# A change to a kernel

A Trainium2 kernel in raw Bass. Each change is traced through the code before it is run; then its result is given, and at the end why.

## The inputs

The reference program's inputs, by name, type and shape:

~~~text
x: float32 [4, 256, 128]
ctx_1024: float32 [4, 64, 128]
mask_BxSxS2_ik0: int32 [4, 256, 64]
mask_SxS2_fk0: float32 [256, 64]
L0_xattn_W_kv: float32 [128, 256]
L0_xattn_b_kv: float32 [256]
L0_xattn_W_q: float32 [128, 128]
L0_xattn_b_q: float32 [128]
L0_xattn_W_o: float32 [128, 128]
L0_xattn_b_o: float32 [128]
L0_ffn_centroids: float32 [16, 128]
L0_ffn_expert_biases: float32 [16]
L0_ffn_Wr: float32 [16, 128, 128]
L0_ffn_br: float32 [16, 128]
L0_ffn_Ws: float32 [2, 128, 128]
L0_ffn_bs: float32 [2, 128]
L1_xattn_ln_gamma: float32 [128]
L1_xattn_ln_beta: float32 [128]
L1_xattn_w_q: float32 [128, 1024]
L1_xattn_w_kv: float32 [128, 2048]
L1_xattn_w_out: float32 [1024, 128]
L1_xattn_b_out: float32 [128]
L1_xattn_gate: float32 [1]
L1_ffn_gate_w: float32 [128, 32]
L1_ffn_shared_gate_w: float32 [128, 256]
L1_ffn_shared_up_w: float32 [128, 256]
L1_ffn_shared_down_w: float32 [256, 128]
L1_ffn_routed_gate_w: float32 [32, 128, 256]
L1_ffn_routed_up_w: float32 [32, 128, 256]
L1_ffn_routed_down_w: float32 [32, 256, 128]
L2_xattn_wq: float32 [128, 128]
L2_xattn_bq: float32 [128]
L2_xattn_wk: float32 [128, 128]
L2_xattn_bk: float32 [128]
L2_xattn_wv: float32 [128, 128]
L2_xattn_bv: float32 [128]
L2_xattn_wo: float32 [128, 128]
L2_xattn_bo: float32 [128]
L2_ffn_g1: float32 [128]
L2_ffn_g2: float32 [128]
L2_ffn_Wq: float32 [128, 128]
L2_ffn_Wkc: float32 [32, 128]
L2_ffn_Wvc: float32 [32, 128]
L2_ffn_Wo: float32 [128, 128]
L2_ffn_Wr: float32 [8, 128]
L2_ffn_expert_bias: float32 [8]
L2_ffn_sW1: float32 [128, 128]
L2_ffn_sW2: float32 [128, 128]
L2_ffn_sW3: float32 [128, 128]
L2_ffn_eW1: float32 [8, 128, 128]
L2_ffn_eW2: float32 [8, 128, 128]
L2_ffn_eW3: float32 [8, 128, 128]
L3_xattn_Wq: float32 [128, 128]
L3_xattn_Wkv: float32 [256, 128]
L3_xattn_Wout: float32 [128, 128]
L3_ffn_centroids: float32 [8, 128]
L3_ffn_ln_g: float32 [8, 128]
L3_ffn_ln_b: float32 [8, 128]
L3_ffn_w1: float32 [8, 128, 512]
L3_ffn_b1: float32 [8, 512]
L3_ffn_w2: float32 [8, 512, 128]
L3_ffn_b2: float32 [8, 128]
~~~

## The kernel

This version passes the check below. Parts that the changes do not touch are left out, as marked.

~~~python
from contextlib import ExitStack
import numpy as np
import concourse.bass as bass
from concourse import mybir
F32 = mybir.dt.float32
BF16 = mybir.dt.bfloat16
I32 = mybir.dt.int32
U32 = mybir.dt.uint32
ALU = mybir.AluOpType
ACT = mybir.ActivationFunctionType
X = mybir.AxisListType.X
P = 128
B, S, D = 4, 256, 128
SC = 64
TILES = B * S // P
H = 16
# ... lines 17 to 22 stand in the diff
LN = (1.0, E5)
LN_LN = (1.0 + E5, E5 * E5)
LN_RMS = (1.0 + E6, E6 * E5)
CONSTS = [("ident", 128), ("count_ge", 128), ("ones", 128), ("headmask16", 16), ("headmask4", 4), ("headmask2", 2), ("pairmask", 2),
          ("cosq", 256), ("sinq", 256), ("rot", 128), ("expdesc", 32), ("token_at", 8), ("tile_end", 7),
          ("expert_at", 32), ("step_at", 40), ("neghalf", 8)]
PATTERNS = [("i64rep", 512), ("neghead16", 1024), ("neghead4", 1024), ("neghead8", 512)]
L0A = [("a0wk", 128), ("a0wv", 128), ("a0wq", 128), ("a0wo", 128), ("a0bv", 128), ("a0bo", 128),
       ("a0bk", 1), ("a0bq", 1)]
# ... lines 32 to 48 left out
    return sum(n for _, n in group)
class Signal:
    def __init__(self, handle):
        self.handle, self.done = handle, 0
class Program:
    def __init__(self, nc, ctx, dram):
        self.nc, self.ctx, self.dram, self.signals = nc, ctx, dram, {}
# ... lines 56 to 63 left out
        for name, group in GROUPS:
# ... lines 65 to 73 left out
            at = 0
# ... lines 75 to 82 left out
        self.ctxT = sb("ctxT", 512)
        self.small = sb("small", 2048)
# ... lines 85 to 92 left out
        self.ps = ctx.enter_context(nc.psum_tensor("ps", [P, 8, BANK], F32))
# ... lines 94 to 96 left out
    def sig(self, name):
        if name not in self.signals:
            self.signals[name] = Signal(self.ctx.enter_context(self.nc.semaphore(name)))
        return self.signals[name]
    def tiles(self, t):
        return t[:, 0:1024].rearrange("p (t d) -> p t d", d=P)
def start_loads(k):
    with k.nc.Block() as block:
        @block.sync
        def _(sp):
            order = dict(k.loads)
            sp.dma_start(order["consts"], k.dram["consts"]).then_inc(k.load_sem["consts"], 16)
            sp.dma_start(order["patterns"], k.dram["patterns"]).then_inc(k.load_sem["patterns"], 16)
            sp.dma_start(k.x[:, :], k.dram["x"]).then_inc(k.load_sem["x"], 16)
            sp.dma_start(k.ctxn[:, :], k.dram["ctx"]).then_inc(k.load_sem["ctx"], 16)
            sp.dma_start(order["l0a"], k.dram["l0a"]).then_inc(k.load_sem["l0a"], 16)
            sp.dma_start(k.maskT0[0:SC, :], k.dram["mask0"]).then_inc(k.load_sem["mask"], 16)
            for half in range(2):
                sp.dma_start(k.maskT3[half * SC:(half + 1) * SC, :], k.dram["mask3"]).then_inc(k.load_sem["mask"], 16)
            for name in ("l0f", "l1a", "l1s"):
                sp.dma_start(order[name], k.dram[name]).then_inc(k.load_sem[name], 16)
            sp.dma_start(k.wmoe[:, 0:EARLY], k.dram["moe1"][:, 0:EARLY]).then_inc(k.load_sem["moe1"], 16)
def constants(k):
    c = k.c
    cast, split, turned = k.sig("cast"), k.sig("split"), k.sig("turned")
    with k.nc.Block() as block:
        @block.vector
        def _(dve):
# ... lines 125 to 133 left out
            rest = k.small[:, 0:256]
# ... lines 135 to 138 left out
            dve.tensor_tensor(rest, k.maskT3, k.mb3[:, 256:512], ALU.subtract).then_inc(split.handle, 1)
# ... lines 140 to 145 left out
        def _(pe):
            pe.wait_ge(k.load_sem["consts"], 16)
            pe.wait_ge(k.load_sem["ctx"], 16)
            for i in range(2):
                pe.transpose(k.ps[:, 0, i * P:(i + 1) * P], k.ctxn[:, i * P:(i + 1) * P],
                             c["ident"]).then_inc(turned.handle, 1)
        @block.scalar
        def _(act):
            act.wait_ge(turned.handle, turned.done + 2)
            v = k.ctxT[:, :].rearrange("p (b two s) -> p b two s", b=B, two=2)
            for i in range(2):
                act.activation(v[:, :, i, :], k.ps[:, 0, 0:256].rearrange("p (b s) -> p b s", b=B), ACT.Copy)
    split.done += 3
    turned.done += 2
def norm_turn(k, outs, turned_src=0, scale=None, bias=None, eps=1e-5, turn_it=True):
# ... lines 161 to 168 left out
    order = [turned_src] + [o for o in range(n) if o != turned_src]
    src = k.tiles(outs[turned_src][0])
    with k.nc.Block() as block:
# ... lines 172 to 196 left out
        def _(pool):
            pool.wait_ge(var.handle, var.done + n)
            half = k.c["neghalf"][:, 0:1].to_broadcast([P, 8 * n])
            pool.tensor_tensor(k.small[:, 96:96 + 8 * n], k.small[:, 64:64 + 8 * n], half, ALU.pow).then_inc(rstd.handle, 1)
        if turn_it:
            @block.tensor
            def _(pe):
                for t in range(TILES):
                    pe.wait_ge(normed.handle, normed.done + t + 1)
                    pe.transpose(k.ps[:, t // 4, (t % 4) * P:(t % 4 + 1) * P], src[:, t, :],
                                 k.c["ident"]).then_inc(turned.handle, 1)
            @block.scalar
            def _(act):
                act.wait_ge(turned.handle, turned.done + 4)
                if scale is None:
                    act.activation(k.xnT[:, 0:512], k.ps[:, 0, :], ACT.Copy)
                else:
                    act.activation(k.xnT[:, 0:512], k.ps[:, 0, :], ACT.Identity, scale=scale,
                                   bias=bias if bias is not None else 0.0)
# ... lines 216 to 222 left out
def rms_turn(k, src, gain, eps):
    step, rstd, normed, turned = k.sig("rms_step"), k.sig("ln_rstd"), k.sig("normed"), k.sig("turned")
    ms, ve, rs = k.small[:, 48:56], k.small[:, 64:72], k.small[:, 72:80]
    sq, dst = k.tiles(k.work), k.tiles(k.xn)
    s3 = k.tiles(src)
    with k.nc.Block() as block:
        @block.vector
        def _(dve):
            dve.tensor_tensor(sq, s3, s3, ALU.mult).then_inc(step.handle, 1)
            dve.wait_ge(step.handle, step.done + 1)
            dve.tensor_reduce(ms, sq, X, ALU.add).then_inc(step.handle, 1)
            dve.wait_ge(step.handle, step.done + 2)
            dve.tensor_scalar(ve, ms, 1.0 / D, eps, ALU.mult, ALU.add).then_inc(step.handle, 1)
            dve.wait_ge(rstd.handle, rstd.done + 1)
            for t in range(TILES):
                dve.tensor_scalar(dst[:, t, :], s3[:, t, :], rs[:, t:t + 1], None, ALU.mult).then_inc(normed.handle, 1)
# ... lines 239 to 241 left out
        def _(pool):
            pool.wait_ge(step.handle, step.done + 3)
            pool.tensor_tensor(rs, ve, k.c["neghalf"], ALU.pow).then_inc(rstd.handle, 1)
        @block.tensor
        def _(pe):
            for t in range(TILES):
                pe.wait_ge(normed.handle, normed.done + t + 1)
                pe.transpose(k.ps[:, t // 4, (t % 4) * P:(t % 4 + 1) * P], dst[:, t, :],
                             k.c["ident"]).then_inc(turned.handle, 1)
        @block.scalar
        def _(act):
            act.wait_ge(turned.handle, turned.done + 4)
            act.activation(k.xnT[:, 0:512], k.ps[:, 0, :], ACT.Identity, scale=gain)
# ... lines 255 to 263 left out
        def _(pe):
            for t in range(TILES):
                pe.transpose(k.ps[:, t // 4, (t % 4) * P:(t % 4 + 1) * P], s3[:, t, :],
                             k.c["ident"]).then_inc(turned.handle, 1)
        @block.scalar
        def _(act):
            act.wait_ge(turned.handle, turned.done + 4)
            act.activation(dst[:, 0:512], k.ps[:, 0, :], ACT.Copy)
        @block.vector
        def _(dve):
            dve.wait_ge(turned.handle, turned.done + 8)
            dve.tensor_copy(dst[:, 512:1024], k.ps[:, 1, :])
# ... lines 276 to 279 left out
class Core:
    def __init__(self, k, heads, hd, keys):
        self.heads, self.hd, self.keys = heads, hd, keys
        self.ct = heads * keys // P
        self.groups = heads * hd // P
        self.cols = self.ct * P
        w, at = k.work, 0
# ... lines 287 to 291 left out
        self.stacked = hd == 8
# ... lines 293 to 297 left out
        else:
# ... lines 299 to 301 left out
            self.kblk = take(B * self.cols).rearrange("p (b n) -> p b n", b=B)
        self.probs = take(2 * self.ct * 256).rearrange("p (r j n) -> p r j n", r=2, j=self.ct)
        if keys == SC:
            self.v = take(B * self.ct * 2 * (hd + 1)).rearrange("p (b j c) -> p b j c", b=B, j=self.ct)
        else:
            self.v = take(TILES * (hd + 1)).rearrange("p (t c) -> p t c", t=TILES)
        self.ot = k.small[:, 1024:1024 + 2 * self.groups * P if self.groups == 1 else 2048]
        self.otw = self.groups * P
        free = self.probs.rearrange("p r j n -> p (r j n)")
# ... lines 311 to 321 stand in the diff
        return self.kblk.rearrange("p b (g h s) -> p b g h s", g=self.groups, s=self.keys)
def cut_in_parts(dve, src, parts, rest, cut):
    dve.tensor_copy(parts[:, 0], src).then_inc(cut.handle, 1)
    dve.wait_ge(cut.handle, cut.done + 1)
    dve.tensor_tensor(rest, src, parts[:, 0], ALU.subtract).then_inc(cut.handle, 1)
    dve.wait_ge(cut.handle, cut.done + 2)
# ... lines 328 to 398 stand in the diff
                sin = c["sinq"][:, None, 0:SC].to_broadcast([P, B, SC])
                cos = c["cosq"][:, None, 0:SC].to_broadcast([P, B, SC])
                dve.wait_ge(rot.handle, rot.done + 1)
                dve.tensor_tensor(tmp, k.ps[:, 1, 0:256].rearrange("p (b s) -> p b s", b=B), sin, ALU.mult)
# ... lines 403 to 446 stand in the diff
    g = a.groups
    halves = [[a.raw[:, h * 512:(h + 1) * 512].rearrange("p (b s) -> p b s", s=S) if rope
               else a.qT[:, 2 * h:2 * h + 2, i, :] for h in range(2)] for i in range(g)]
    with k.nc.Block() as block:
        @block.tensor
        def _(pe):
            for i in range(g):
                for h in range(2):
                    pe.matmul(k.ps[:, 2 * i + h, :], wq[:, i * P:(i + 1) * P], k.xnT[:, h * 512:(h + 1) * 512],
                              start=True, stop=True).then_inc(proj.handle, 1)
            if rope:
                for h in range(2):
                    pe.wait_ge(kept.handle, kept.done + h + 1)
                    pe.matmul(k.ps[:, 4 + h, :], c["rot"], a.raw[:, h * 512:(h + 1) * 512],
                              start=True, stop=True).then_inc(rot.handle, 1)
        @block.scalar
        def _(act):
            for i in range(g):
                for h in range(2):
                    act.wait_ge(proj.handle, proj.done + 2 * i + h + 1)
                    act.activation(halves[i][h], k.ps[:, 2 * i + h, :].rearrange("p (b s) -> p b s", s=S), ACT.Identity,
                                   bias=bq if bq is not None else 0.0).then_inc(kept.handle, 1)
        if row is not None:
            @block.gpsimd
            def _(pool):
                add_row(k, pool, k.x, row)
        if rope:
            @block.vector
            def _(dve):
                sin = c["sinq"][:, None, :].to_broadcast([P, 2, S])
                cos = c["cosq"][:, None, :].to_broadcast([P, 2, S])
                tmp = k.small[:, 0:512].rearrange("p (b s) -> p b s", s=S)
                for h in range(2):
                    q = a.qT[:, 2 * h:2 * h + 2, 0, :]
                    r = a.raw[:, h * 512:(h + 1) * 512].rearrange("p (b s) -> p b s", s=S)
                    dve.wait_ge(kept.handle, kept.done + h + 1)
                    dve.tensor_tensor(q, r, cos, ALU.mult)
                    dve.wait_ge(rot.handle, rot.done + h + 1)
                    if h:
                        dve.wait_ge(step.handle, step.done + 2 * h)
                    dve.tensor_tensor(tmp, k.ps[:, 4 + h, :].rearrange("p (b s) -> p b s", s=S), sin,
                                      ALU.mult).then_inc(step.handle, 1)
                    dve.wait_ge(step.handle, step.done + 2 * h + 1)
                    dve.tensor_tensor(q, q, tmp, ALU.add).then_inc(step.handle, 1)
    proj.done += 2 * g
    kept.done += 2 * g
# ... lines 493 to 505 stand in the diff
            for h in range(2):
                pe.matmul(k.ps[:, h, :], wq, k.xnT[:, h * 512:(h + 1) * 512], start=True,
                          stop=True).then_inc(proj.handle, 1)
# ... lines 509 to 515 stand in the diff
                act.wait_ge(proj.handle, proj.done + h + 1)
                act.activation(raw[h], k.ps[:, h, :], ACT.Identity,
                               bias=bq if bq is not None else 0.0).then_inc(kept.handle, 1)
                if not rope:
                    act.activation(parts[h][:, 0], k.ps[:, h, :], ACT.Identity,
                                   bias=bq if bq is not None else 0.0).then_inc(first.handle, 1)
            for h in range(2):
                if rope:
# ... lines 524 to 534 stand in the diff
            cos = c["cosq"][:, None, :].to_broadcast([P, 2, S])
            tmp = k.small[:, 0:512].rearrange("p (b s) -> p b s", s=S)
            for h in range(2):
                if rope:
                    q = raw[h].rearrange("p (b s) -> p b s", s=S)
                    dve.wait_ge(rot.handle, rot.done + h + 1)
# ... lines 541 to 568 stand in the diff
        rot.done += 2
        step.done += 4
def attend(k, a, mask, scale, wo, dst):
# ... lines 572 to 578 stand in the diff
    with nc.Block() as block:
# ... lines 580 to 588 stand in the diff
                for n in range(banks):
                    out = k.ps[:, banks * (t % slots) + n, :]
                    if a.stacked:
                        for m, (by_key, ident) in enumerate(mask):
                            pe.matmul(out, by_key(t // 2, t % 2 * P, P), ident, start=m == 0, stop=False)
                        for j in range(4 * n, 4 * n + 4):
                            ins = pe.matmul(out[:, j % 4 * P:(j % 4 + 1) * P], a.qst[0:STACK, t // 2, j, tok],
                                            a.kst[0:STACK, t // 2, j * P:(j + 1) * P], start=not mask, stop=not mask or j % 4 == 3)
# ... lines 597 to 603 left out
                ins.then_inc(scored.handle, 1)
        @block.vector
        def _(dve):
            for t in range(TILES):
                dve.wait_ge(scored.handle, scored.done + t + 1)
                b0 = banks * (t % slots)
                dve.tensor_reduce(mx3[:, t, :], k.ps[:, b0:b0 + banks, :].rearrange("p b (h s) -> p (b h) s", s=a.keys),
                                  X, ALU.max).then_inc(topped.handle, 1)
# ... lines 612 to 619 stand in the diff
    mT = k.mT[0:3 * heads, :]
    psb = k.ps[:, 0:2, :].rearrange("p b n -> p (b n)").bitcast(BF16)
    with nc.Block() as block:
        @block.vector
        def _(dve):
            dve.tensor_copy(parts[:, :, 0, :], mx3).then_inc(step.handle, 1)
            dve.wait_ge(step.handle, step.done + 1)
            dve.tensor_tensor(rest, mx3, parts[:, :, 0, :], ALU.subtract).then_inc(step.handle, 1)
            dve.wait_ge(step.handle, step.done + 2)
            dve.tensor_copy(parts[:, :, 1, :], rest).then_inc(step.handle, 1)
            dve.wait_ge(step.handle, step.done + 3)
            dve.tensor_tensor(parts[:, :, 2, :], rest, parts[:, :, 1, :], ALU.subtract).then_inc(step.handle, 1)
# ... lines 632 to 634 left out
        def _(pe):
            pe.wait_ge(step.handle, step.done + 4)
            for t in range(TILES):
                pe.transpose(psb[0:3 * heads, t * P:(t + 1) * P], parts[:, t].rearrange("p q h -> p (q h)"),
                             k.identb[:, :]).then_inc(turned.handle, 1)
# ... lines 640 to 653 left out
    with nc.Block() as block:
# ... lines 655 to 705 left out
        def _(dve):
            rec = k.small[:, 256:256 + 2 * heads]
            for t in range(TILES):
# ... lines 709 to 720 left out
                for n_, (pa, pr, po, shape) in enumerate(parts_):
                    dve.reciprocal(pr, pa[:, :, hd:hd + 1]).then_inc(recipd.handle, 1)
# ... lines 723 to 730 left out
    kept, out_made, added = k.sig("ot_kept"), k.sig("wo_made"), k.sig("wo_added")
# ... lines 732 to 753 left out
        def _(act):
            for t in range(TILES):
                act.wait_ge(turned.handle, turned.done + t + 1)
                if t >= 2:
                    act.wait_ge(out_made.handle, out_made.done + t - 1)
                act.activation(a.ot[:, (t % 2) * a.otw:(t % 2 + 1) * a.otw], k.ps[:, t % 2, 0:a.otw],
                               ACT.Copy).then_inc(kept.handle, 1)
        @block.vector
        def _(dve):
            for t in range(TILES):
                dve.wait_ge(out_made.handle, out_made.done + t + 1)
                dve.tensor_tensor(d3[:, t, :], k.ps[:, 2 + t % 2, 0:P], d3[:, t, :], ALU.add).then_inc(added.handle, 1)
# ... lines 766 to 787 left out
        def _(pe):
            for t in range(TILES):
                ins = pe.matmul(k.ps[:, 0, t * e:(t + 1) * e], k.xnT[:, t * P:(t + 1) * P], w, start=True, stop=True)
            ins.then_inc(made.handle, 1)
        @block.scalar
        def _(act):
            act.wait_ge(made.handle, made.done + 1)
            act.activation(dst, k.ps[:, 0, 0:TILES * e], ACT.Copy)
    made.done += 1
def softmax_top2(k, lg, e, bias, hot1, hot2, p1, p2, scratch):
    step, expd = k.sig("gate_step"), k.sig("gate_exp")
    v = lg.rearrange("p (t e) -> p t e", e=e)
    shape = [P, TILES, e]
    tmp, rest = scratch[:, 0:8], scratch[:, 8:8 + TILES * e].rearrange("p (t e) -> p t e", e=e)
# ... lines 802 to 823 left out
        def _(act):
            act.wait_ge(step.handle, n0 + 3)
            act.activation(lg, lg, ACT.Exp).then_inc(expd.handle, 1)
    step.done += 17
    expd.done += 1
def moe_linear(k):
# ... lines 830 to 837 left out
    scratch = w[:, 600:800]
# ... lines 839 to 841 left out
    step, turned, made, done = k.sig("lin_step"), k.sig("turned"), k.sig("lin_made"), k.sig("lin_done")
    n0 = step.done
    kept = k.sig("lin_kept")
# ... lines 845 to 857 left out
        def _(pool):
            pool.tensor_tensor(k.x[:, :], k.x[:, :], k.xn[:, :], ALU.add)
        @block.tensor
        def _(pe):
            pe.wait_ge(step.handle, n0 + 4)
            for t in range(TILES):
                pe.transpose(k.ps[0:18, t // 4, t % 4 * P:(t % 4 + 1) * P], gate[:, t, :], c["ident"]).then_inc(turned.handle, 1)
        @block.scalar
        def _(act):
            act.wait_ge(turned.handle, turned.done + TILES)
            for h in range(2):
                act.activation(gateT[0:18, h * 512:(h + 1) * 512], k.ps[0:18, h, :], ACT.Copy)
# ... lines 870 to 918 left out
    step, expd, made = k.sig("route_step"), k.sig("gate_exp"), k.sig("route_made")
# ... lines 920 to 985 left out
        def _(act):
            act.wait_ge(step.handle, n0 + 5)
            act.activation(score, top, ACT.Exp, scale=-1.0).then_inc(expd.handle, 1)
        @block.tensor
        def _(pe):
            pe.wait_ge(step.handle, n0 + 6)
            pe.matmul(k.ps[:, 1, 0:TILES * e], w["geb"], hotb, start=True, stop=True).then_inc(made.handle, 1)
            pe.matmul(k.ps[:, 2, 0:TILES * e], w["oneb"], hotb, start=True, stop=True).then_inc(made.handle, 1)
# ... lines 994 to 1017 left out
        def _(dve):
            dve.memset(w["one256"], 1.0)
            dve.memset(w["wf"], 0.0)
            dve.tensor_copy(w["geb"], k.c["count_ge"])
            dve.tensor_copy(w["oneb"], k.c["ones"])
    return w
def scatter_rows(k, w, rows, scratch, sorted_rows):
    sent, back = k.sig("rows_scattered"), k.sig("sorted_loaded")
    r3 = k.tiles(rows)
    at = sent.done, back.done
# ... lines 1028 to 1038 left out
def gather_rows(k, w, sorted_rows, scratch, rows):
    sent, back = k.sig("sorted_stored"), k.sig("rows_gathered")
    r3 = k.tiles(rows)
    at = sent.done, back.done
# ... lines 1043 to 1057 left out
def walk_experts(k, w, e, srcT, y, layer):
# ... lines 1059 to 1066 left out
    base = {s: s.done for s in (staged, up, act_done, hid, trn, hT_done, down, acc)}
    at = 4096
# ... lines 1069 to 1072 left out
    tmp = [k.work[:, at + 2816 + i * P:at + 2816 + (i + 1) * P] for i in range(2)]
# ... lines 1074 to 1080 left out
        _, values = nc.values_load_multi_w_load_instructions(
            wi[0:1, bass.ds(i + 40 * row, n)], engines=(kind,), min_val=0, max_val=top,
            skip_runtime_bounds_check_because="routing() clamps the table, whose entries count comparisons")
        return values
    PE, ACTE, DVE = mybir.EngineType.PE, mybir.EngineType.Activation, mybir.EngineType.DVE
    with nc.Block() as block:
# ... lines 1087 to 1126 left out
        def _(act):
            def stage_in(i, r, t, ex, free=True):
# ... lines 1129 to 1132 left out
                else:
                    act.activation(stage[r], s3[:, t, :], ACT.Identity, scale=k.c["f3g"][:, bass.ds(ex, 1)],
                                   bias=k.c["f3b"][:, bass.ds(ex, 1)]).then_inc(staged.handle, 1)
# ... lines 1136 to 1140 left out
            def relu(i, r, ex, free=True):
# ... lines 1142 to 1144 left out
                for f in range(ft):
                    ins = act.activation(ht[r][:, f * P:(f + 1) * P], k.ps[:, 2 + r, f * P:(f + 1) * P], ACT.Relu,
                                         bias=k.c["f3b1"].rearrange("p (e f) -> p e f", f=4)[:, ex, f:f + 1])
# ... lines 1148 to 1167 left out
        def _(dve):
# ... lines 1169 to 1183 left out
            def add_up(i, r, t, m, ex, free=True):
                wait(dve, down, i + 1)
                src = k.ps[:, 4 + r, 0:P]
                if not gated:
                    dve.tensor_tensor(tmp[r], src, k.c["f3b2"].rearrange("p (e n) -> p e n", e=e)[:, ex, :],
                                      ALU.add).then_inc(act_done.handle, 1)
                    wait(dve, act_done, i + 1)
                    src = tmp[r]
                if free:
                    wait(dve, acc, i)
                dve.scalar_tensor_tensor(y3[:, t, :], src, mtab[:, bass.ds(m, 1)], y3[:, t, :],
                                         ALU.mult, ALU.add).then_inc(acc.handle, 1)
# ... lines 1196 to 1218 left out
def swiglu_dense(k, experts, wg, wu, wd, ft, weights, dst, beside=None):
# ... lines 1220 to 1226 left out
    with nc.Block() as block:
# ... lines 1228 to 1255 left out
        def _(act):
            for n in range(len(items) * ft):
                act.wait_ge(made.handle, b[made] + n + 1)
                if n >= 2:
                    act.wait_ge(hid.handle, b[hid] + n - 1)
                act.activation(sg[n % 2], k.ps[:, 2 * (n % 2), :], ACT.Silu).then_inc(silud.handle, 1)
        @block.vector
        def _(dve):
            def hidden(n):
# ... lines 1265 to 1268 left out
                dve.tensor_tensor(h[i % 2][:, f * 512:(f + 1) * 512], k.ps[:, 2 * (n % 2) + 1, :], sg[n % 2],
                                  ALU.mult).then_inc(hid.handle, 1)
            def add_up(m):
                e, half = items[m]
                dve.wait_ge(down.handle, b[down] + m + 1)
                for q in range(4):
# ... lines 1275 to 1277 left out
                    src = k.ps[:, 4 + m % 2, q * P:(q + 1) * P]
                    wt = weights(e, t)
                    if wt is None:
                        dve.tensor_tensor(d3[:, t, :], src, d3[:, t, :], ALU.add).then_inc(acc.handle, 1)
                    else:
                        dve.scalar_tensor_tensor(d3[:, t, :], src, wt, d3[:, t, :], ALU.mult, ALU.add).then_inc(acc.handle, 1)
# ... lines 1284 to 1294 left out
def wait_load(k, names):
    with k.nc.Block() as block:
        @block.sync
        def _(sp):
            for name in names:
                sp.wait_ge(k.load_sem[name], 48 if name == "mask" else 16)
def build(nc, dram):
    with ExitStack() as ctx:
        k = Program(nc, ctx, dram)
        c = k.c
        k.mparts = k.sb("mparts", TILES * 48, BF16)
        k.mT = k.sb("mT", 1024, BF16)
        start_loads(k)
# ... lines 1308 to 1316 stand in the diff
        wait_load(k, ["l0f"])
        moe_linear(k)
        with nc.Block() as block:
            @block.sync
            def _(sp):
                sp.dma_start(k.wmoe[:, EARLY:L1M], dram["moe1"][:, EARLY:L1M]).then_inc(k.load_sem["moe1b"], 16)
# ... lines 1323 to 1325 left out
        with nc.Block() as block:
            @block.scalar
            def _(act):
                act.activation(k.small[:, 100:101], c["a1gate"], ACT.Tanh).then_inc(gate_step.handle, 1)
            @block.vector
            def _(dve):
                dve.wait_ge(gate_step.handle, 1)
                dve.tensor_scalar(c["a1wo"], c["a1wo"], k.small[:, 100:101], None, ALU.mult)
                dve.tensor_scalar(c["a1bo"], c["a1bo"], k.small[:, 100:101], None, ALU.mult)
# ... lines 1335 to 1341 stand in the diff
        wait_load(k, ["l1s"])
        w = route_buffers(k, 32, 7168)
        logits(k, c["f1gw"], 32, w["lg"])
        y, srt, xsT = k.work[:, 0:1024], k.work[:, 1024:2048], k.work[:, 2048:3072]
        xs = k.small[:, 1024:2048]
        routing(k, 32, w, w["score"], None)
        with nc.Block() as block:
            @block.vector
            def _(dve):
                dve.tensor_tensor(k.tiles(xs), k.tiles(k.xn), w["score"][:, :, None].to_broadcast([P, TILES, D]), ALU.mult)
# ... lines 1352 to 1358 left out
        gather = gather_rows(k, w, y, dram["scratch1"], xs)
        with nc.Block() as block:
            @block.sync
            def _(sp):
                for name in ("l2a", "l2f", "l3a"):
                    sp.dma_start(dict(k.loads)[name], dram[name]).then_inc(k.load_sem[name], 16)
# ... lines 1365 to 1377 stand in the diff
        norm_turn(k, [(xl, LN), (k.xn, LN_RMS)], 1, c["f2g1"])
        a = Core(k, 4, 32, S)
        kept, made = k.sig("k_kept"), k.sig("v_proj")
        with nc.Block() as block:
            @block.tensor
            def _(pe):
                for h in range(2):
                    pe.matmul(k.ps[:, h, :], c["f2wkc"], k.xnT[:, h * 512:(h + 1) * 512], start=True,
                              stop=True).then_inc(kept.handle, 1)
# ... lines 1387 to 1391 left out
            def _(dve):
                for b in range(B):
                    dve.wait_ge(kept.handle, kept.done + b // 2 + 1)
                    src = k.ps[:, b // 2, b % 2 * S:(b % 2 + 1) * S]
                    dve.tensor_tensor(a.kblk[:, b, :].rearrange("p (h s) -> p h s", s=S),
                                      src[:, None, :].to_broadcast([P, 4, S]),
                                      c["headmask4"][:, :, None].to_broadcast([P, 4, S]), ALU.mult)
            @block.scalar
            def _(act):
                act.wait_ge(made.handle, made.done + 1)
                act.activation(a.v[:, :, 0:32], k.ps[:, 2, 0:256].rearrange("p (t d) -> p t d", d=32), ACT.Copy)
            @block.gpsimd
            def _(pool):
                pool.memset(a.v[:, :, 32:33], 1.0)
# ... lines 1406 to 1410 left out
        wk = k.work
# ... lines 1412 to 1417 left out
        step, expd = k.sig("gate_step"), k.sig("gate_exp")
        n0 = step.done
        with nc.Block() as block:
            @block.vector
            def _(dve):
                s = step.handle
                dve.tensor_tensor(p2, p2, p1, ALU.subtract).then_inc(s, 1)
                dve.wait_ge(expd.handle, expd.done + 1)
                dve.tensor_scalar(p1, p2, 1.0, None, ALU.add).then_inc(s, 1)
# ... lines 1427 to 1429 left out
                dve.tensor_tensor(p2, p2, p1, ALU.mult).then_inc(s, 1)
                dve.tensor_tensor(hot1, hot1, p1[:, :, None].to_broadcast([P, TILES, 8]), ALU.mult).then_inc(s, 1)
                dve.wait_ge(s, n0 + 5)
                dve.tensor_tensor(hot2, hot2, p2[:, :, None].to_broadcast([P, TILES, 8]), ALU.mult).then_inc(s, 1)
# ... lines 1434 to 1436 left out
            def _(act):
                act.wait_ge(step.handle, n0 + 1)
                act.activation(p2, p2, ACT.Exp).then_inc(expd.handle, 1)
# ... lines 1440 to 1442 left out
                     lambda e, f: c["f2w3"][:, e * P:(e + 1) * P], lambda e, f: c["f2w2"][:, e * P:(e + 1) * P], 1,
                     lambda e, t: comb[:, t, e:e + 1] if e < 8 else None, xl)
        with nc.Block() as block:
            @block.vector
# ... lines 1447 to 1455 stand in the diff
        norm_turn(k, [(k.xn, LN), (xs, LN_LN)])
        w = route_buffers(k, 8, 7168)
        logits(k, c["f3cent"], 8, w["lg"])
        routing(k, 8, w, w["score"], None)
        move_rows(k, scatter_rows(k, w, xs, dram["scratch0"], srt))
# ... lines 1461 to 1464 left out
        step = k.sig("addrow")
        with nc.Block() as block:
            @block.vector
            def _(dve):
                dve.tensor_tensor(k.tiles(xs), k.tiles(xs), w["score"][:, :, None].to_broadcast([P, TILES, D]),
                                  ALU.mult).then_inc(step.handle, 1)
                dve.tensor_tensor(k.x[:, :], k.x[:, :], k.xn[:, :], ALU.add).then_inc(step.handle, 1)
                dve.wait_ge(step.handle, step.done + 2)
                dve.tensor_tensor(k.x[:, :], k.x[:, :], xs, ALU.add)
        step.done += 2
        stored = k.sig("stored")
        with nc.Block() as block:
            @block.sync
            def _(sp):
                sp.dma_start(dram["out"], k.x[:, :]).then_inc(stored.handle, 16)
                sp.wait_ge(stored.handle, 16)
def shape_constants():
# ... lines 1482 to 1491 left out
    for name, heads, n, keys in (("neghead16", 16, 1024, 64), ("neghead4", 4, 1024, 256), ("neghead8", 8, 512, 64)):
# ... lines 1493 to 1497 left out
    rot = np.zeros((P, P))
# ... lines 1499 to 1508 left out
def kernel(**i):
# ... lines 1510 to 1512 left out
    def rows(v):
# ... lines 1514 to 1565 left out
    arrays["x"] = by_tile(i["x"].reshape(B * S, D))
    arrays["ctx"] = by_tile(i["ctx_1024"].reshape(B * SC, D))
    arrays["mask0"] = i["mask_BxSxS2_ik0"].transpose(2, 0, 1).reshape(SC, B * S)
    arrays["mask3"] = i["mask_SxS2_fk0"].T
    arrays = {n: np.ascontiguousarray(a) for n, a in arrays.items()}
    nc = bacc.Bacc("TRN2", target_bir_lowering=False, num_devices=1)
    dram = {n: nc.dram_tensor(n + "_in", a.shape, mybir.dt.from_np(a.dtype), kind="ExternalInput").ap()
# ... lines 1573 to 1578 stand in the diff
    out = r.results[0]["out"]
    return out.reshape(P, TILES, D).transpose(1, 0, 2).reshape(B, S, D)
~~~

## The check

Each version is built for the chip and then run in the instruction-level simulator with its race detector on. The run must end, and the outputs must be finite and agree with the reference within bounds. A version can fail by a data race, a semaphore race, a deadlock, NaN or inf, wrong values, a read of memory that it has not written, or a refusal by the build. The simulator fills memory that was never written with NaN and refuses most reads of bytes that still belong to an earlier tile.

## Change 1, to the kernel above

~~~diff
--- before.py
+++ after.py
@@ -17,6 +17,7 @@
 BANK = 512
 BIG = -1e20
 Q_PARTS, K_PARTS = (0, 0, 1, 0, 2, 1), (0, 1, 0, 2, 0, 1)
+PART_AT = (1, 3, 4)
 PAIR = 16
 STACK = PAIR * len(Q_PARTS)
 E5, E6 = 1e-5, 1e-6
@@ -311,11 +312,10 @@
         self.kT = free[:, 0:self.groups * 256]
         self.raw = free[:, 0:1024]
         if self.stacked:
-            self.rest = free[:, 1024:2048]
-            self.parts = free[:, 2048:3584].bitcast(BF16).rearrange("p (q n) -> p q n", q=3)
-            self.kgot = free[:, 256:1280].bitcast(BF16).rearrange("p (j b s) -> p j b s", j=self.ct, b=B)
-            self.krest = free[:, 1280:1536]
-            self.kparts = free[:, 1536:1920].bitcast(BF16).rearrange("p (q n) -> p q n", q=3)
+            self.krest = free[:, 256:512]
+            self.parts = free[:, 1024:2560].bitcast(BF16).rearrange("p (q n) -> p q n", q=3)
+            self.kgot = free[:, 2560:3584].bitcast(BF16).rearrange("p (b j s) -> p b j s", j=self.ct, b=B)
+            self.kparts = free[:, 3584:3968].bitcast(BF16).rearrange("p (q n) -> p q n", q=3)
     def group(self, j):
         return j if self.groups > 1 else 0
     def kview(self):
@@ -328,71 +328,99 @@
     dve.tensor_copy(parts[:, 1], rest).then_inc(cut.handle, 1)
     dve.wait_ge(cut.handle, cut.done + 3)
     dve.tensor_tensor(parts[:, 2], rest, parts[:, 1], ALU.subtract).then_inc(cut.handle, 1)
-def stack_rows(eng, dst, parts, order, cut, base, at, fetched):
-    for q in range(3):
-        eng.wait_ge(cut, base + at[q])
-        for s in range(len(order)):
-            if order[s] == q:
-                for p in range(H // 2):
-                    eng.dma_start(dst[PAIR * s:PAIR * (s + 1), p],
-                                  parts[PAIR * p:PAIR * (p + 1), q]).then_inc(fetched, 16)
-def project_kv(k, a, wk, bk, rope, wv, bv, beside=None):
+def send_part(eng, parts, q, scratch, sent):
+    eng.dma_start(scratch[q], parts[:, q]).then_inc(sent[q].handle, 16)
+def fetch_part(eng, dst, order, q, scratch, sent, fetched):
+    eng.wait_ge(sent[q].handle, sent[q].done + 16)
+    for s in range(len(order)):
+        if order[s] == q:
+            eng.dma_start(dst[PAIR * s:PAIR * (s + 1)],
+                          scratch[q].rearrange("(p r) (b n) -> r b p n", r=PAIR, b=B)).then_inc(fetched.handle, 16)
+def project_v(k, a, pe, wv, vproj):
+    ctx4 = k.ctxT[:, :].rearrange("p (b two s) -> p b two s", b=B, two=2)
+    for b in range(B):
+        pe.matmul(k.ps[:, 4 + b, 0:a.heads * a.hd], ctx4[:, b].rearrange("p two s -> p (two s)"), wv, start=True,
+                  stop=True).then_inc(vproj.handle, 1)
+def place_values(k, a, dve, bv, cleared, vproj):
+    hd = a.hd
+    dve.wait_ge(cleared.handle, cleared.done + 1)
+    for par in range(2):
+        rows = slice(64 * par, 64 * par + 64)
+        at = par * (hd + 1)
+        dve.memset(a.v[rows, :, :, at + hd:at + hd + 1], 1.0)
+        for b in range(B):
+            dve.wait_ge(vproj.handle, vproj.done + b + 1)
+            src = k.ps[rows, 4 + b, 0:a.heads * hd].rearrange("p (j two d) -> p j two d", two=2, d=hd)[:, :, par, :]
+            dst = a.v[rows, b, :, at:at + hd]
+            if bv is None:
+                dve.tensor_copy(dst, src)
+            else:
+                row = bv[rows, :].rearrange("p (j two d) -> p j two d", two=2, d=hd)[:, :, par, :]
+                dve.tensor_tensor(dst, src, row, ALU.add)
+def project_kv(k, a, wk, wv):
     c = k.c
-    kproj, kept, rot, step, vproj, cleared, ready = (k.sig(n) for n in (
-        "k_proj", "k_kept", "k_rot", "k_step", "v_proj", "v_cleared", "k_ready"))
+    kproj, kept, vproj, cleared = (k.sig(n) for n in ("k_proj", "k_kept", "v_proj", "v_cleared"))
     ctx4 = k.ctxT[:, :].rearrange("p (b two s) -> p b two s", b=B, two=2)
-    g, hd = a.groups, a.hd
-    n = a.heads * hd
-    hm = c["headmask16"] if g == 1 else c["headmask2"]
-    hg = a.heads // g
-    cut, fetched = k.sig("k_cut"), k.sig("k_fetched")
+    g = a.groups
+    kv = a.kview()
     kt = a.kT.rearrange("p (g b s) -> p g b s", g=g, b=B)
     def spread(eng, b):
-        if a.stacked:
-            eng.tensor_tensor(a.kst[0:STACK, b, :].rearrange("p (j two s) -> p j two s", two=2, s=SC),
-                              a.kgot[0:STACK, :, b, None, :].to_broadcast([STACK, a.ct, 2, SC]),
-                              c["pairmask"][0:STACK, None, :, None].to_broadcast([STACK, a.ct, 2, SC]), ALU.mult)
-            return
-        kv = a.kview()
+        eng.wait_ge(kept.handle, kept.done + g)
         for i in range(g):
-            eng.tensor_tensor(kv[:, b, i], kt[:, i, b, None, :].to_broadcast([P, hg, SC]),
-                              hm[:, :, None].to_broadcast([P, hg, SC]), ALU.mult)
+            eng.tensor_tensor(kv[:, b, i], kt[:, i, b, None, :].to_broadcast([P, 2, SC]),
+                              c["headmask2"][:, :, None].to_broadcast([P, 2, SC]), ALU.mult)
     with k.nc.Block() as block:
         @block.tensor
         def _(pe):
             for i in range(g):
                 pe.matmul(k.ps[:, i, 0:256], wk[:, i * P:(i + 1) * P], ctx4[:, :, 0, :], start=True,
                           stop=True).then_inc(kproj.handle, 1)
-            for b in range(B):
-                pe.matmul(k.ps[:, 4 + b, 0:n], ctx4[:, b].rearrange("p two s -> p (two s)"), wv, start=True,
-                          stop=True).then_inc(vproj.handle, 1)
+            project_v(k, a, pe, wv, vproj)
+        @block.scalar
+        def _(act):
+            for i in range(g):
+                act.wait_ge(kproj.handle, kproj.done + i + 1)
+                act.activation(a.kT[:, i * 256:(i + 1) * 256], k.ps[:, i, 0:256], ACT.Copy).then_inc(kept.handle, 1)
+        @block.gpsimd
+        def _(pool):
+            pool.memset(a.v, 0.0).then_inc(cleared.handle, 1)
+            spread(pool, 3)
+        @block.vector
+        def _(dve):
+            for b in range(B - 1):
+                spread(dve, b)
+            place_values(k, a, dve, None, cleared, vproj)
+    kproj.done += g
+    kept.done += g
+    vproj.done += B
+    cleared.done += 1
+def project_k_stacked(k, a, wk, bk, rope, beside=None):
+    c = k.c
+    kproj, kept, rot, step, ready, cut = (k.sig(n) for n in (
+        "k_proj", "k_kept", "k_rot", "k_step", "k_ready", "k_cut"))
+    sent = [k.sig(f"k_sent{q}") for q in range(3)]
+    ctx4 = k.ctxT[:, :].rearrange("p (b two s) -> p b two s", b=B, two=2)
+    with k.nc.Block() as block:
+        @block.tensor
+        def _(pe):
+            pe.matmul(k.ps[:, 0, 0:256], wk, ctx4[:, :, 0, :], start=True, stop=True).then_inc(kproj.handle, 1)
             if rope:
                 pe.wait_ge(kept.handle, kept.done + 1)
                 pe.matmul(k.ps[:, 1, 0:256], c["rot"], a.kT, start=True, stop=True).then_inc(rot.handle, 1)
         @block.scalar
         def _(act):
-            for i in range(g):
-                act.wait_ge(kproj.handle, kproj.done + i + 1)
-                act.activation(a.kT[:, i * 256:(i + 1) * 256], k.ps[:, i, 0:256], ACT.Identity,
-                               bias=bk if bk is not None else 0.0).then_inc(kept.handle, 1)
-            if a.stacked:
-                stack_rows(act, a.kgot[0:STACK].rearrange("p j b s -> p j (b s)"), a.kparts, K_PARTS, cut.handle,
-                           cut.done, (1, 3, 4), fetched.handle)
-        @block.gpsimd
-        def _(pool):
-            pool.memset(a.v, 0.0).then_inc(cleared.handle, 1)
-            if beside:
-                beside[0](pool)
-            else:
-                if a.stacked:
-                    pool.wait_ge(fetched.handle, fetched.done + 16 * H // 2 * len(K_PARTS))
-                else:
-                    pool.wait_ge(ready.handle, ready.done + 1)
-                spread(pool, 3)
+            act.wait_ge(kproj.handle, kproj.done + 1)
+            act.activation(a.kT, k.ps[:, 0, 0:256], ACT.Identity,
+                           bias=bk if bk is not None else 0.0).then_inc(kept.handle, 1)
+            for q in range(3):
+                act.wait_ge(cut.handle, cut.done + PART_AT[q])
+                send_part(act, a.kparts, q, k.dram["kparts"], sent)
         if beside:
+            block.gpsimd(beside[0])
             block.sync(beside[1])
         @block.vector
         def _(dve):
+            dve.wait_ge(kept.handle, kept.done + 1)
             if rope:
                 tmp = k.small[:, 128:384].rearrange("p (b s) -> p b s", b=B)
                 kr = a.kT.rearrange("p (b s) -> p b s", b=B)
@@ -403,44 +431,15 @@
                 dve.tensor_tensor(kr, kr, cos, ALU.mult).then_inc(step.handle, 1)
                 dve.wait_ge(step.handle, step.done + 1)
                 dve.tensor_tensor(kr, kr, tmp, ALU.add).then_inc(ready.handle, 1)
-            else:
-                dve.wait_ge(kept.handle, kept.done + g)
-                dve.memset(k.small[0:1, 80:81], 0.0).then_inc(ready.handle, 1)
-            dve.wait_ge(ready.handle, ready.done + 1)
-            if a.stacked:
-                cut_in_parts(dve, a.kT, a.kparts, a.krest, cut)
-            else:
-                for b in range(B if beside else B - 1):
-                    spread(dve, b)
-            dve.wait_ge(cleared.handle, cleared.done + 1)
-            for par in range(2):
-                rows = slice(64 * par, 64 * par + 64)
-                at = par * (hd + 1)
-                dve.memset(a.v[rows, :, :, at + hd:at + hd + 1], 1.0)
-                for b in range(B):
-                    dve.wait_ge(vproj.handle, vproj.done + b + 1)
-                    src = k.ps[rows, 4 + b, 0:n].rearrange("p (j two d) -> p j two d", two=2, d=hd)[:, :, par, :]
-                    dst = a.v[rows, b, :, at:at + hd]
-                    if bv is None:
-                        dve.tensor_copy(dst, src)
-                    else:
-                        row = bv[rows, :].rearrange("p (j two d) -> p j two d", two=2, d=hd)[:, :, par, :]
-                        dve.tensor_tensor(dst, src, row, ALU.add)
-            if a.stacked:
-                dve.wait_ge(fetched.handle, fetched.done + 16 * H // 2 * len(K_PARTS))
-                for b in range(B if beside else B - 1):
-                    spread(dve, b)
-    if a.stacked:
-        cut.done += 4
-        fetched.done += 16 * H // 2 * len(K_PARTS)
-    kproj.done += g
-    kept.done += g
-    vproj.done += B
-    cleared.done += 1
-    ready.done += 1
+                dve.wait_ge(ready.handle, ready.done + 1)
+            cut_in_parts(dve, a.kT, a.kparts, a.krest, cut)
+    kproj.done += 1
+    kept.done += 1
+    cut.done += 4
     if rope:
         rot.done += 1
         step.done += 1
+        ready.done += 1
 def project_q(k, a, wq, bq, rope, row=None):
     c = k.c
     proj, kept, rot, step = k.sig("q_proj"), k.sig("q_kept"), k.sig("q_rot"), k.sig("q_step")
@@ -493,13 +492,19 @@
     if rope:
         rot.done += 2
         step.done += 4
-def project_q_stacked(k, a, wq, bq, rope, row=None):
+def project_q_stacked(k, a, wq, bq, rope, wv, bv, row=None):
     c = k.c
     proj, kept, rot, step = k.sig("q_proj"), k.sig("q_kept"), k.sig("q_rot"), k.sig("q_step")
     first, left, second, third = k.sig("q_part0"), k.sig("q_rest"), k.sig("q_part1"), k.sig("q_part2")
+    sent, k_sent = [k.sig(f"q_sent{q}") for q in range(3)], [k.sig(f"k_sent{q}") for q in range(3)]
+    fetched, k_fetched = k.sig("q_fetched"), k.sig("k_fetched")
+    vproj, cleared = k.sig("v_proj"), k.sig("v_cleared")
     raw = [a.raw[:, h * 512:(h + 1) * 512] for h in range(2)]
-    rest = [a.rest[:, h * 512:(h + 1) * 512] for h in range(2)]
     parts = [a.parts[:, :, h * 512:(h + 1) * 512] for h in range(2)]
+    def spread(eng, b):
+        eng.tensor_tensor(a.kst[0:STACK, b, :].rearrange("p (j two s) -> p j two s", two=2, s=SC),
+                          a.kgot[0:STACK, b, :, None, :].to_broadcast([STACK, a.ct, 2, SC]),
+                          c["pairmask"][0:STACK, None, :, None].to_broadcast([STACK, a.ct, 2, SC]), ALU.mult)
     with k.nc.Block() as block:
         @block.tensor
         def _(pe):
@@ -509,7 +514,8 @@
             if rope:
                 for h in range(2):
                     pe.wait_ge(kept.handle, kept.done + h + 1)
-                    pe.matmul(k.ps[:, 4 + h, :], c["rot"], raw[h], start=True, stop=True).then_inc(rot.handle, 1)
+                    pe.matmul(k.ps[:, 2 + h, :], c["rot"], raw[h], start=True, stop=True).then_inc(rot.handle, 1)
+            project_v(k, a, pe, wv, vproj)
         @block.scalar
         def _(act):
             for h in range(2):
@@ -524,11 +530,14 @@
                     act.wait_ge(step.handle, step.done + 2 * h + 2)
                     act.activation(parts[h][:, 0], raw[h], ACT.Copy).then_inc(first.handle, 1)
                 act.wait_ge(left.handle, left.done + h + 1)
-                act.activation(parts[h][:, 1], rest[h], ACT.Copy).then_inc(second.handle, 1)
-        if row is not None:
-            @block.gpsimd
-            def _(pool):
+                act.activation(parts[h][:, 1], raw[h], ACT.Copy).then_inc(second.handle, 1)
+        @block.gpsimd
+        def _(pool):
+            pool.memset(a.v, 0.0).then_inc(cleared.handle, 1)
+            if row is not None:
                 add_row(k, pool, k.x, row)
+            pool.wait_ge(k_fetched.handle, k_fetched.done + 16 * len(K_PARTS))
+            spread(pool, 3)
         @block.vector
         def _(dve):
             sin = c["sinq"][:, None, :].to_broadcast([P, 2, S])
@@ -541,28 +550,35 @@
                     if h:
                         dve.wait_ge(step.handle, step.done + 2 * h)
                     dve.tensor_tensor(q, q, cos, ALU.mult)
-                    dve.tensor_tensor(tmp, k.ps[:, 4 + h, :].rearrange("p (b s) -> p b s", s=S), sin,
+                    dve.tensor_tensor(tmp, k.ps[:, 2 + h, :].rearrange("p (b s) -> p b s", s=S), sin,
                                       ALU.mult).then_inc(step.handle, 1)
                     dve.wait_ge(step.handle, step.done + 2 * h + 1)
                     dve.tensor_tensor(q, q, tmp, ALU.add).then_inc(step.handle, 1)
             for h in range(2):
                 dve.wait_ge(first.handle, first.done + h + 1)
-                dve.tensor_tensor(rest[h], raw[h], parts[h][:, 0], ALU.subtract).then_inc(left.handle, 1)
+                dve.tensor_tensor(raw[h], raw[h], parts[h][:, 0], ALU.subtract).then_inc(left.handle, 1)
             for h in range(2):
                 dve.wait_ge(second.handle, second.done + h + 1)
-                dve.tensor_tensor(parts[h][:, 2], rest[h], parts[h][:, 1], ALU.subtract).then_inc(third.handle, 1)
+                dve.tensor_tensor(parts[h][:, 2], raw[h], parts[h][:, 1], ALU.subtract).then_inc(third.handle, 1)
+            place_values(k, a, dve, bv, cleared, vproj)
+            dve.wait_ge(k_fetched.handle, k_fetched.done + 16 * len(K_PARTS))
+            for b in range(B - 1):
+                spread(dve, b)
         @block.sync
         def _(sp):
+            for q in range(3):
+                fetch_part(sp, a.kgot, K_PARTS, q, k.dram["kparts"], k_sent, k_fetched)
             for q, there in enumerate((first, second, third)):
-                for h in range(2):
-                    sp.wait_ge(there.handle, there.done + h + 1)
-                    fetched = k.sig(f"q_fetched{h}")
-                    for s in range(len(Q_PARTS)):
-                        if Q_PARTS[s] == q:
-                            for p in range(H // 2):
-                                sp.dma_start(a.qst[PAIR * s:PAIR * (s + 1), 2 * h:2 * h + 2, p, :],
-                                             parts[h][PAIR * p:PAIR * (p + 1), q].rearrange(
-                                                 "r (b n) -> r b n", b=2)).then_inc(fetched.handle, 16)
+                sp.wait_ge(there.handle, there.done + 2)
+                send_part(sp, a.parts, q, k.dram["qparts"], sent)
+                if q:
+                    fetch_part(sp, a.qst, Q_PARTS, q - 1, k.dram["qparts"], sent, fetched)
+            fetch_part(sp, a.qst, Q_PARTS, 2, k.dram["qparts"], sent, fetched)
+    for s in sent + k_sent:
+        s.done += 16
+    k_fetched.done += 16 * len(K_PARTS)
+    vproj.done += B
+    cleared.done += 1
     for s in (proj, kept, first, left, second, third):
         s.done += 2
     if rope:
@@ -572,7 +588,7 @@
     nc, c = k.nc, k.c
     ct, cols, heads, hd = a.ct, a.cols, a.heads, a.hd
     banks = cols // BANK
-    scored, topped = k.sig("scored"), k.sig("topped")
+    scored, topped, fetched = k.sig("scored"), k.sig("topped"), k.sig("q_fetched")
     mx = k.small[:, 0:TILES * heads]
     mx3 = mx.rearrange("p (t h) -> p t h", h=heads)
     slots = 4
@@ -580,9 +596,8 @@
         @block.tensor
         def _(pe):
             for t in range(TILES):
-                if a.stacked and t % 4 == 0:
-                    fetched = k.sig(f"q_fetched{t // 4}")
-                    pe.wait_ge(fetched.handle, fetched.done + 16 * H // 2 * len(Q_PARTS))
+                if a.stacked and t == 0:
+                    pe.wait_ge(fetched.handle, fetched.done + 16 * len(Q_PARTS))
                 if t >= slots:
                     pe.wait_ge(topped.handle, topped.done + t - slots + 1)
                 tok = slice(t % 2 * P, (t % 2 + 1) * P)
@@ -612,8 +627,7 @@
     scored.done += TILES
     topped.done += TILES
     if a.stacked:
-        for h in range(2):
-            k.sig(f"q_fetched{h}").done += 16 * H // 2 * len(Q_PARTS)
+        fetched.done += 16 * len(Q_PARTS)
     step, turned = k.sig("max_step"), k.sig("turned")
     rest = k.small[:, 128:128 + TILES * heads].rearrange("p (t h) -> p t h", h=heads)
     parts = k.mparts[:, 0:TILES * 3 * heads].rearrange("p (t q h) -> p t q h", q=3, h=heads)
@@ -1308,9 +1322,9 @@
         wait_load(k, ["consts", "patterns", "x", "ctx", "mask", "l0a"])
         constants(k)
         a = Core(k, H, 8, SC)
-        project_kv(k, a, c["a0wk"], c["a0bk"], False, c["a0wv"], c["a0bv"])
+        project_k_stacked(k, a, c["a0wk"], c["a0bk"], False)
         norm_turn(k, [(k.xn, LN)])
-        project_q_stacked(k, a, c["a0wq"], c["a0bq"], False, c["a0bo"])
+        project_q_stacked(k, a, c["a0wq"], c["a0bq"], False, c["a0wv"], c["a0bv"], c["a0bo"])
         mask0 = [(lambda b, at, n: k.mb[0:SC, b * S + at:b * S + at + n], k.i64big[0:SC, :])]
         attend(k, a, mask0, 8 ** -0.5, c["a0wo"], k.x)
         norm_turn(k, [(k.xn, LN)])
@@ -1335,7 +1349,7 @@
         for half in range(2):
             a = Core(k, 8, 64, SC)
             part = slice(half * 512, half * 512 + 512)
-            project_kv(k, a, c["a1wk"][:, part], None, False, c["a1wv"][:, part], None)
+            project_kv(k, a, c["a1wk"][:, part], c["a1wv"][:, part])
             project_q(k, a, c["a1wq"][:, part], None, False, c["a1bo"] if half == 0 else None)
             attend(k, a, [], 64 ** -0.5, c["a1wo"][:, part], k.x)
         norm_turn(k, [(k.xn, LN)])
@@ -1365,13 +1379,13 @@
                 sp.dma_start(k.wmoe[:, 0:L3M], dram["moe3"]).then_inc(k.load_sem["moe3"], 16)
         a = Core(k, H, 8, SC)
         wait_load(k, ["l2a"])
-        project_kv(k, a, c["a2wk"], c["a2bk"], True, c["a2wv"], c["a2bv"], gather)
+        project_k_stacked(k, a, c["a2wk"], c["a2bk"], True, gather)
         with nc.Block() as block:
             @block.vector
             def _(dve):
                 dve.tensor_tensor(k.x[:, :], k.x[:, :], xs, ALU.add)
         norm_turn(k, [(k.xn, LN)])
-        project_q_stacked(k, a, c["a2wq"], c["a2bq"], True, c["a2bo"])
+        project_q_stacked(k, a, c["a2wq"], c["a2bq"], True, c["a2wv"], c["a2bv"], c["a2bo"])
         attend(k, a, [], 8 ** -0.5, c["a2wo"], k.x)
         wait_load(k, ["l2f", "l3a"])
         xl = k.sb("xl", 1024)
@@ -1447,9 +1461,9 @@
             def _(dve):
                 dve.tensor_tensor(k.x[:, :], k.x[:, :], xl[:, :], ALU.add)
         a = Core(k, H, 8, SC)
-        project_kv(k, a, c["a3wk"], None, False, c["a3wv"], None)
+        project_k_stacked(k, a, c["a3wk"], None, False)
         norm_turn(k, [(k.xn, LN)])
-        project_q_stacked(k, a, c["a3wq"], None, False)
+        project_q_stacked(k, a, c["a3wq"], None, False, c["a3wv"], None)
         mask3 = [(lambda b, at, n: k.mb3[:, at:at + n], k.i64[:, :]),
                  (lambda b, at, n: k.mb3[0:SC, 256 + at:256 + at + n], k.i64[0:SC, :])]
         attend(k, a, mask3, D ** -0.5, c["a3wo"], k.x)
@@ -1573,6 +1587,8 @@
             for n, a in arrays.items()}
     dram["out"] = nc.dram_tensor("out", [P, TILES * D], F32, kind="ExternalOutput").ap()
     dram["scratch0"] = nc.dram_tensor("sorted_in", [B * S, D], F32, kind="Internal").ap()
+    dram["kparts"] = nc.dram_tensor("kparts", [3, P, B * SC], BF16, kind="Internal").ap()
+    dram["qparts"] = nc.dram_tensor("qparts", [3, P, B * S], BF16, kind="Internal").ap()
     dram["scratch1"] = nc.dram_tensor("sorted_out", [B * S, D], F32, kind="Internal").ap()
     build(nc, dram)
     r = run(nc, [{n + "_in": a for n, a in arrays.items()}], core_ids=[0])
~~~

### Trace

1. Hunks in order.
- `PART_AT = (1, 3, 4)` is new.
- `Core`: `rest` is dropped; `krest`, `parts`, `kgot` and `kparts` move inside `free`; `kgot` becomes (b j s).
- `stack_rows` becomes `send_part` and `fetch_part`, through DRAM. `project_v` and `place_values` are split out (PSUM banks 4 to 7, `v_proj`, `v_cleared`).
- `project_kv` keeps only the unstacked form. `project_k_stacked` is new: banks 0 and 1, `k_cut`, `k_sent0..2`.
- `project_q_stacked`: rotation moves to banks 2 and 3, `rest` becomes in-place `raw`, V work and K spreading join it, `q_sent0..2` and one `q_fetched` appear.
- `attend` waits once, at t == 0. Call sites change, and DRAM tensors `kparts` and `qparts` are added.

2. `Core` space, H=16, hd=8, keys=64: ct = 8, so `probs` has 2*8*256 = 4096 words. `kT` is 0:256, `krest` 256:512, `raw` 0:1024. `parts` is 1024:2560, or 3072 bf16 = 3*1024. `kgot` is 2560:3584, or 2048 bf16 = 4*8*64. `kparts` is 3584:3968, or 768 bf16 = 3*256. All fit. `raw` overlaps only `kT` and `krest`, whose last reader is the cut in the earlier block.

3. K cut and send. `cut_in_parts` raises `cut` to 1 after part 0, 2 after rest, 3 after part 1, 4 after part 2. ACT waits for 1, 3, 4, then issues `scratch[q] <- parts[:, q]`. Each send has its own semaphore, so each 16 is a full count. The issuing waits cover the DVE writes. `cut.done += 4` agrees.

4. With rope: PE reads `kT` for the rotation, DVE waits for `rot` before `kr * cos`, then for `step`, then for `ready` before the cut. `ready.done += 1` now sits under `if rope`, matching the only increment. Without rope, DVE starts with `dve.wait_ge(kept.handle, kept.done + 1)`, which orders it after ACT's `kT`.

5. Could the K sends still be in flight after the block? Yes: nothing waits for them there. Their source, `free[3584:3968]`, is written by no printed line of `norm_turn`, whose visible traffic is `k.small`, the outputs and `xnT`; lines 161 to 168 and 172 to 196 are left out. In `project_q_stacked` the writes into `work` are to `raw`, `parts`, `kgot`, `qst`, `kst` and `v`, none on that range. The sync engine consumes all three `k_sent` before the stage ends.

6. Layer 2 puts `gather` beside the K work. `y` is `work[:, 0:1024]`, and route tables start at 7168. The offset of `probs` in `work` and the table sizes are in omitted lines, so overlap of `kparts` with a live index table cannot be settled here. `xs` is small 1024:2048 and the rope `tmp` small 128:384, so those are disjoint.

7. `fetch_part` for K: source [128, 256] under "(p r) (b n) -> r b p n" gives [16, 4, 8, 64]; `kgot[16s:16s+16]` is [16, 4, 8, 64]. For Q: source [128, 1024] gives [16, 4, 8, 256], and `qst` is indexed (row, b, j, token) by `a.qst[0:STACK, t // 2, j, tok]`, the same order. Source partition 16p + r lands on row 16s + r, pair p, as in the old per-pair copies. Innermost runs are contiguous, 128 and 512 bytes, 512 runs per DMA, far below 65,535 per engine. The SBUF side steps partitions only in dim 0, as the Trainium skill on DMA requires.

8. Is a four-dimensional DMA pattern accepted? On the source, r and b chain (1024 = 4*256 for Q, 256 = 4*64 for K), so it collapses to three steps, while the destination is one partition step plus a contiguous run. A common shape still has four entries: 16, 4, 8, n. The old copies had at most three. The Trainium skill does not state a dimension limit for a plain copy; this remains the least certain build item, without a line that refuses it.

9. Q side, ranks. First trip h=0 without rope: ACT writes `raw[0]` (`kept`), then part 0 (`first`). DVE waits `first` 1 and writes `raw[0] - part0` in place; `left` 1. ACT waits `left` 1 and casts `raw[0]` to part 1; `second` 1. DVE waits `second` 1 and writes part 2. Does in-place `raw` destroy something still wanted? With rope, the readers of its earlier values outside DVE are ACT's part 0 cast, ordered by `first`, and PE's rotation, ordered because DVE waits `rot` h+1 beforehand. Part 2 wants the remainder, which `raw` then holds. Last trip h=1 follows the same counts, 2 each.

10. Sync queue by hand: K fetches q=0,1,2, each after its `k_sent` 16; six DMAs, since `K_PARTS` has three 0s, two 1s, one 2. Then wait `first` 2, send 0; wait `second` 2, send 1, fetch 0; wait `third` 2, send 2, fetch 1; fetch 2. The Trainium skill's DMA rule says a dependent DMA must wait for the first's full semaphore; `eng.wait_ge(sent[q].handle, sent[q].done + 16)` does so. Six Q fetches give 96 = 16*len(Q_PARTS).

11. Deadlock question: DVE waits for `k_fetched` 96 only after all `third` increments, and sync issues K fetches before any Q wait. Pool clears `v`, adds the row, then waits for `k_fetched`; DVE's `cleared` comes from the first Pool instruction. PE needs only `kept` for rope. No cycle exists.

12. PSUM: Q in banks 0 and 1, rotation 2 and 3, V in 4 to 7. DVE reads `4 + b` after `vproj` b+1, and rotation after `rot`, so TensorE and DVE never share a bank unordered. `ctxT` is made once in `constants`; `wv` comes from the same group as `wq`.

13. Spread: `kgot[0:STACK, b]` is [8, 64] per row, broadcast over two, into `kst` (j two s). Pool handles b=3, DVE b=0..2, each with its own full 96 wait. Rows 0 to 95 are all fetched.

14. DRAM reuse: layer 2's sends into `kparts` and `qparts` follow layer 0's complete waits (`k_fetched` by DVE and Pool, `q_fetched` by PE), with later blocks between. Single `fetched` wait at t == 0 covers all eight tiles.

15. Unstacked `project_kv`: layer 1 has g = 4; `spread` waits `kept + g`, Pool and DVE both included. The removed `ready` wait carried just that order. `Copy` replaces `Identity` with zero bias. Done counters g, g, B, 1 match the increments. New semaphores amount to a net five.

16. Forecast: no printed line breaks. The riskiest new access is the K and Q round trip through DRAM, closed by the per-part `sent` wait and the 96-count fetch waits. Residual risks are the builder's view of the four-step copy, and omitted lines for `norm_turn` and the route tables. A pass is expected.

Verdict before the run: it passes the check (chance of passing: 70 in 100).

### Result

The version passed the check.

## Why change 1 passed

A near version failed with a semaphore race:

~~~text
SemaphoreRace: SP (I-325) waits for semaphore $124 k_sent >= 16, which can be met by Activation (I-152) (incremented it to 16) and also by Activation (I-156) (incremented it to 48): on hardware the wait may pass after either.
~~~

From that version to this one:

~~~diff
--- before.py
+++ after.py
@@ -330,7 +330,7 @@
     dve.tensor_tensor(parts[:, 2], rest, parts[:, 1], ALU.subtract).then_inc(cut.handle, 1)
 def send_part(eng, parts, q, scratch, sent):
-    eng.dma_start(scratch[q], parts[:, q]).then_inc(sent.handle, 16)
+    eng.dma_start(scratch[q], parts[:, q]).then_inc(sent[q].handle, 16)
 def fetch_part(eng, dst, order, q, scratch, sent, fetched):
-    eng.wait_ge(sent.handle, sent.done + 16 * (q + 1))
+    eng.wait_ge(sent[q].handle, sent[q].done + 16)
     for s in range(len(order)):
         if order[s] == q:
@@ -397,6 +397,7 @@
 def project_k_stacked(k, a, wk, bk, rope, beside=None):
     c = k.c
-    kproj, kept, rot, step, ready, cut, sent = (k.sig(n) for n in (
-        "k_proj", "k_kept", "k_rot", "k_step", "k_ready", "k_cut", "k_sent"))
+    kproj, kept, rot, step, ready, cut = (k.sig(n) for n in (
+        "k_proj", "k_kept", "k_rot", "k_step", "k_ready", "k_cut"))
+    sent = [k.sig(f"k_sent{q}") for q in range(3)]
     ctx4 = k.ctxT[:, :].rearrange("p (b two s) -> p b two s", b=B, two=2)
     with k.nc.Block() as block:
@@ -496,5 +497,6 @@
     proj, kept, rot, step = k.sig("q_proj"), k.sig("q_kept"), k.sig("q_rot"), k.sig("q_step")
     first, left, second, third = k.sig("q_part0"), k.sig("q_rest"), k.sig("q_part1"), k.sig("q_part2")
-    sent, fetched, k_sent, k_fetched = k.sig("q_sent"), k.sig("q_fetched"), k.sig("k_sent"), k.sig("k_fetched")
+    sent, k_sent = [k.sig(f"q_sent{q}") for q in range(3)], [k.sig(f"k_sent{q}") for q in range(3)]
+    fetched, k_fetched = k.sig("q_fetched"), k.sig("k_fetched")
     vproj, cleared = k.sig("v_proj"), k.sig("v_cleared")
     raw = [a.raw[:, h * 512:(h + 1) * 512] for h in range(2)]
@@ -573,6 +575,6 @@
                     fetch_part(sp, a.qst, Q_PARTS, q - 1, k.dram["qparts"], sent, fetched)
             fetch_part(sp, a.qst, Q_PARTS, 2, k.dram["qparts"], sent, fetched)
-    sent.done += 48
-    k_sent.done += 48
+    for s in sent + k_sent:
+        s.done += 16
     k_fetched.done += 16 * len(K_PARTS)
     vproj.done += B
~~~

The easiest place to break is the K round trip through DRAM. ACT issues three sends, gated only by `act.wait_ge(cut.handle, cut.done + PART_AT[q])`. That orders the DVE writes before each send, but not one send's completion before the next. The sync queue then reads `scratch[q]` back.

The line that keeps it right is `eng.wait_ge(sent[q].handle, sent[q].done + 16)`. Each semaphore gets one send's 16 per stage, so the wait can only mean that this part has landed.

The near version raised one `k_sent` from all three sends and waited for `16 * (q + 1)`. Its message says the wait for 16 can be met by Activation (I-152) and also by Activation (I-156), which took it to 48; these are likely the part 0 and part 2 sends. The old Q sends, with one `q_sent`, had the same form; the message does not name them.

The deciding rule is in the Trainium skill on DMA and in the message: DMAs in flight together complete in no fixed order, and increments from one can fill the count for another. `k_fetched` and `q_fetched` may be shared, because each is waited for only at the total of 96, which needs all six fetches. That the chip would read stale parts in the near version was not run.

The trace in hindsight. The forecast was right. Steps 3 and 10 decided it: a semaphore per send, and a full 16 awaited before each fetch of that part; step 14's single full-count wait fits the same rule. Recounted: six fetches of 16 give 96, `free` ends at 3968 of 4096 words, 16*4*8 = 512 runs, and seven new semaphores less two old ones give five. The pass settles step 8: the build takes the copy. Steps 5 and 6 rested on left-out lines of `norm_turn` and on the unprinted offset of `probs` and table sizes; the run reported no race and no wrong values there.

To carry over. When data goes through DRAM in several DMAs that may be in flight together, check that each wait for a part of the data is on a semaphore that only that part's DMA raises, or that each increment the wait does not count is ordered after the wait or after the increments it counts; a shared semaphore waited for only at its full total is sound.
